# A change to a kernel

A Trainium2 kernel in raw Bass. Each change is traced through the code before it is run; then its result is given, and at the end why.

## The inputs

From the reference program:

~~~python
kernel_name = 'mk_vit_tower_cls_d1_tok_img768_r4_23d01a'
~~~

The reference program's inputs, by name, type and shape:

~~~text
x: float32 [64, 3, 112, 112]
cls_tok: float32 [1, 1, 192]
L0_tok_W: float32 [3840, 192]
L0_tok_b: float32 [192]
L0_tok_gamma: float32 [192]
L0_tok_beta: float32 [192]
L0_attn_Wq: float32 [192, 96]
L0_attn_Wk: float32 [192, 96]
L0_attn_Wv: float32 [192, 192]
L0_attn_Wgk1: float32 [192, 16]
L0_attn_Wgk2: float32 [16, 96]
L0_attn_bgk2: float32 [96]
L0_attn_Wg: float32 [192, 192]
L0_attn_o_norm_w: float32 [16]
L0_attn_Wo: float32 [192, 192]
L0_ffn_f_know: float32 [128, 192, 128]
L0_ffn_r_know: float32 [128, 128, 192]
L0_ffn_W_fk: float32 [192, 64]
L0_ffn_b_fk: float32 [64]
L0_ffn_W_rk: float32 [192, 64]
L0_ffn_b_rk: float32 [64]
L0_ffn_emb_fk: float32 [128, 64]
L0_ffn_emb_rk: float32 [128, 64]
~~~

## The kernel

This version passes the check below. Parts that the changes do not touch are left out, as marked.

~~~python
from contextlib import ExitStack
import numpy as np
import concourse.bass as bass
from concourse import mybir
from concourse.alu_op_type import AluOpType as ALU
ACT = mybir.ActivationFunctionType
F32, BF16 = mybir.dt.float32, mybir.dt.bfloat16
I32, U32, U16 = mybir.dt.int32, mybir.dt.uint32, mybir.dt.uint16
AX = mybir.AxisListType
EXP_LN_SET = 6
B, C, HW, PATCH = 64, 3, 112, 16
GRID = HW // PATCH
NPATCH = GRID * GRID
T = NPATCH + 1
D, KD, H = 192, 96, 12
HK, HV = KD // H, D // H
LR = 16
DH = D // 2
PAIRS = B // 2
ROWS = 2 * T
PROWS = 2 * NPATCH
WIN = PATCH + 2
HALF = WIN // 2
KC = C * WIN
KHI = 64
# ... lines 26 to 29 left out
NTOK = B * T
NTILE = NTOK // 128
NN, R, DS, TOPK = 128, 128, 64, 4
GQ = 4
UNIT = 64
HALVES = ((0, (NTILE + 1) // 2), ((NTILE + 1) // 2, NTILE))
# ... lines 36 to 39 left out
NGH = tuple(groups_of(b - a) for a, b in HALVES)
NG = sum(NGH)
SLOTS = NG * GQ * 128
SH = ((1, 1), (2, 2), (2, 0), (0, 2), (0, 0))
def vit_kernel(nc, x, cls_tok, tok_W, tok_b, tok_gamma, tok_beta, Wq, Wk, Wv, Wgk1, Wgk2, bgk2, Wg,
               o_norm_w, Wo, f_know, r_know, W_fk, b_fk, W_rk, b_rk, emb_fk, emb_rk, out):
    h1_d = nc.dram_tensor("h1_d", [NTOK, D], F32, kind="Internal").ap()
    xs_d = nc.dram_tensor("xs_d", [SLOTS, D], F32, kind="Internal").ap()
    hp_d = nc.dram_tensor("hp_d", [SLOTS, R], F32, kind="Internal").ap()
    hs_d = nc.dram_tensor("hs_d", [SLOTS, R], F32, kind="Internal").ap()
    op_d = nc.dram_tensor("op_d", [SLOTS, D], F32, kind="Internal").ap()
    out_d = out.rearrange("b t d -> (b t) d")
    with ExitStack() as top:
        def sbt(name, shape, dt=F32):
            return top.enter_context(nc.sbuf_tensor(name, shape, dt))
        know = sbt("know", [128, NN * 2 * R])
        ident = sbt("ident", [128, 128])
        mhalf = sbt("mhalf", [128, 1])
        zeros = sbt("zeros", [128, ZW])
        psum = [top.enter_context(nc.psum_tensor(f"bank{i}", [128, 512], F32)) for i in range(8)]
        sems = {}
        def S(name):
            if name not in sems:
                sems[name] = top.enter_context(nc.semaphore(name))
            return sems[name]
        def hold(eng, name, value, who):
            eng.wait_ge(S(name), value)
            eng.sem_inc(S(f"passed_{who}"), 1)
        K = dict(nc=nc, S=S, hold=hold, zeros=zeros, know=know, ident=ident, mhalf=mhalf, psum=psum, h1_d=h1_d, xs_d=xs_d,
                 hp_d=hp_d, hs_d=hs_d, op_d=op_d, out_d=out_d)
        part1(K, x, cls_tok, tok_W, tok_b, tok_gamma, tok_beta, Wq, Wk, Wv, Wgk1, Wgk2, bgk2, Wg, o_norm_w, Wo,
              f_know)
        part2(K, f_know, r_know, W_fk, b_fk, W_rk, b_rk, emb_fk, emb_rk)
# ... lines 73 to 78 stand in the diff
    flat = dst.rearrange("(p r) d -> p (r d)", p=128)
    eng.dma_start(flat[:, bass.ds(at * ZW, n * ZW)].rearrange("p (n m) -> p n m", n=n),
                  zeros[:, :].unsqueeze(1).to_broadcast([128, n, ZW])).then_inc(S("zeroed"), 16)
def part1(K, x, cls_tok, tok_W, tok_b, tok_gamma, tok_beta, Wq, Wk, Wv, Wgk1, Wgk2, bgk2, Wg, o_norm_w, Wo,
          f_know):
    nc, know, ident, mhalf, psum, zeros = (K[k] for k in ("nc", "know", "ident", "mhalf", "psum", "zeros"))
    h1_d, xs_d = K["h1_d"], K["xs_d"]
    with ExitStack() as ctx:
        def sb(name, shape, dt=F32):
            return ctx.enter_context(nc.sbuf_tensor(name, shape, dt))
        S, hold = K["S"], K["hold"]
        tail0 = TAIL * 2 * R
        h_res = know[:, tail0:tail0 + PAIRS * D].rearrange("p (i d) -> p i d", d=D)
        gate = know[0:DH, tail0 + PAIRS * D:tail0 + PAIRS * (D + 2 * ROWS)].rearrange("p (i k c) -> p i k c", k=2, c=ROWS)
        stage = know[:, 0:5 * HALF * D].rearrange("p (s v e) -> p s v e", s=5, v=HALF)
# ... lines 94 to 96 left out
        wq = sb("wq", [DH, 2, KD]); wk = sb("wk", [DH, 2, KD])
        wgk = sb("wgk", [DH, 2, KD]); wgk1T = sb("wgk1T", [LR, 2, DH])
        wgk1 = sb("wgk1", [DH, 2, LR]); wgk2 = sb("wgk2", [LR, KD])
        wv = sb("wv", [DH, 2, D]); wg = sb("wg", [DH, 2, D]); wo = sb("wo", [DH, 2, D])
        onw = sb("onw", [DH, 1]); bgk = sb("bgk", [KD, 1])
# ... lines 102 to 118 left out
        ps_tok, ps_T, ps_qkg, ps_vg, ps_sa, ps_sb, ps_o, ps_wo = psum
        block = ctx.enter_context(nc.Block())
        N, DEPTH = PAIRS, 5
        T0 = 6
        def ticks(eng, body):
            for t in range(T0):
                body(t, t % 2, lambda d, t=t: 0 <= t - d < N, t)
            with eng.Fori(0, (N - 2 - T0) // 2) as j:
                for u in range(2):
                    body(T0 + u + 2 * j, u, lambda d: True, T0)
            for t in range(N - 2, N + DEPTH):
# ... lines 130 to 148 stand in the diff
                    src = xr[:, :, bass.ds(i * 2 + b, 1), :, :]
                    for c in range(C):
                        p = c * WIN
                        eng.dma_start(raw[p + 1:p + 17, u, b, :, 1:1 + HW], src[c, :, 0]).then_inc(S(f"rows{u}"), 16)
                    eng.dma_start(raw[0:KC:WIN, u, b, 1:GRID, 1:1 + HW],
# ... lines 154 to 163 stand in the diff
            with eng.Fori(0, NCHUNK) as j:
                for u in range(2):
                    hold(eng, "img", 4 * j + 2 * u + 2, "sp")
                    load_rows(2 * j + 2 + u, u)
                    if u == 0:
                        for half in range(2):
                            eng.dma_start(know[0:DH, bass.ds(j * (KCH * 2 * R), KCH * 2 * R)].rearrange(
                                              "p (n k r) -> p n k r", k=2, r=R)[:, :, half, :],
                                          f_know[bass.ds(j * KCH, KCH), half * DH:(half + 1) * DH, :].rearrange("n p r -> p n r")
                                          ).then_inc(S("know_in"), 16)
# ... lines 174 to 190 stand in the diff
            eng.memset(causal[:, :], 0.0).then_inc(S("cst"), 1)
# ... lines 192 to 203 left out
                                  pattern=[[step, tile.shape[1]]], channel_multiplier=channel).then_inc(S("masks"), 1)
# ... lines 205 to 218 left out
            def tick(t, u, has, first):
                if has(0):
                    eng.wait_ge(S("ve0"), t + 1)
                    power(rs0[0:PROWS, :], ve[0:PROWS, 0:1], 1, "rs0")
                    eng.wait_ge(S("ve1"), t + 1)
                    power(rs1[0:ROWS, :], ve[0:ROWS, 1:2], 1, "rs1")
                if has(1):
                    i = t - 1
                    eng.wait_ge(S("qt"), i + 1)
                    if first >= 3:
                        eng.wait_ge(S("scores"), i - 1)
                    for b in range(2):
                        eng.tensor_tensor(qx[:, 1 - u, b, :, :], qt[:, b, :].unsqueeze(1).to_broadcast([KD, H, T]),
                                          headm[:, :].unsqueeze(2).to_broadcast([KD, H, T]),
                                          ALU.mult).then_inc(S("qx"), 1)
            ticks(eng, tick)
        @block.scalar
        def _(eng):
# ... lines 237 to 252 stand in the diff
                    if reused:
                        hold(eng, "tok", i - 1, "act")
                eng.activation(img[half * KHI:half * KHI + KC, u, :, :, 0:XW - HALF],
                               raw[:, u, :, :, half * HALF:half * HALF + XW - HALF], ACT.Copy).then_inc(S("img"), 1)
# ... lines 257 to 263 stand in the diff
                    if first >= 2:
                        eng.wait_ge(S("proj"), i)
                    src = ps_T[0:DH, 0:2 * ROWS].rearrange("p (k c) -> p k c", k=2)
                    eng.activation(hnT[:, :, :, 0:NPATCH], src[:, :, 0:PROWS].rearrange("p k (b t) -> p k b t", b=2),
                                   ACT.Copy).then_inc(S("hnT"), 1)
                    eng.activation(hnT[:, :, :, NPATCH], src[:, :, PROWS:ROWS], ACT.Copy).then_inc(S("hnT"), 1)
                if has(-1):
                    spread(t + 1, 1 - u, 0, first >= 1)
# ... lines 272 to 277 stand in the diff
                    eng.activation(zz[:, :], gk, ACT.Identity, bias=bgk[:, 0:1]).then_inc(S("zz"), 1)
# ... lines 279 to 329 left out
            ticks(eng, tick)
        @block.vector
# ... lines 332 to 351 stand in the diff
                hold(eng, f"st{l}", i + 1, "dve")
                eng.bn_aggr(mv[0:rows, l, :], st6[0:rows, l, :]).then_inc(S(f"mv{l}"), 1)
            def variance(rows, l, i):
                eng.wait_ge(S(f"mv{l}"), i + 1)
# ... lines 356 to 361 stand in the diff
                if has(4):
                    eng.wait_ge(S("rs_est"), n + 1)
                    eng.tensor_tensor(rs_sq[:, :], rs_est[:, :], rs_est[:, :], ALU.mult).then_inc(S("newton"), 1)
# ... lines 365 to 483 left out
                if has(2):
# ... lines 485 to 488 left out
                    for n, bank in enumerate((ps_sa, ps_sb)):
                        eng.tensor_tensor(att[:, u, 6 * n:6 * n + 6, :],
                                          bank[:, 0:300].rearrange("p (h t) -> p h t", h=6),
                                          causal[:, :].unsqueeze(1).to_broadcast([128, 6, T]),
                                          ALU.mult).then_inc(S("att"), 1)
# ... lines 494 to 500 stand in the diff
            eng.wait_ge(S("wgk"), 1)
            for k in range(2):
# ... lines 503 to 508 stand in the diff
                    eng.wait_ge(S("img"), 2 * i + 2)
                    if first >= 1:
                        eng.wait_ge(S("s0"), i)
                    for v in range(HALF):
                        lhs = img[:, u, :, :, :].rearrange("p b y w -> p (b y w)")[:, v:v + PATCH * (PROWS - 1) + 1:PATCH]
                        last = eng.matmul(ps_tok[0:PROWS, 0:D], lhs, weff[:, v, :], start=(v == 0), stop=(v == HALF - 1))
                    last.then_inc(S("tok"), 1)
                if has(1):
# ... lines 517 to 522 left out
                    for k in range(2):
                        last = eng.transpose(ps_T[0:DH, k * ROWS:(k + 1) * ROWS], xn[:, k * DH:(k + 1) * DH],
                                             ident[0:ROWS, 0:ROWS])
                    last.then_inc(S("T1"), 1)
# ... lines 527 to 532 stand in the diff
                        last = eng.matmul(ps_wo[0:ROWS, 0:D], oT[:, 1 - u, k, :], wo[:, k, :], start=(k == 0), stop=(k == 1))
                    last.then_inc(S("wo"), 1)
                if has(1):
                    i = t - 1
                    eng.wait_ge(S("hnT"), 2 * i + 2)
# ... lines 538 to 543 stand in the diff
                                              start=(k == 0), stop=(k == 1))
                    last.then_inc(S("gkps"), 1)
# ... lines 546 to 587 left out
def part2(K, f_know, r_know, W_fk, b_fk, W_rk, b_rk, emb_fk, emb_rk):
    nc, S, hold, know, ident, mhalf, psum, zeros = (
        K[k] for k in ("nc", "S", "hold", "know", "ident", "mhalf", "psum", "zeros"))
    h1_d, out_d = K["h1_d"], K["out_d"]
    sorted_in = (K["xs_d"], K["hs_d"])
    sorted_out = (K["hp_d"], K["op_d"])
    width_in, width_out = (D, R), (R, D)
    UG = GQ * 128 // UNIT
    NU = NG * UG
    HU = tuple(g * UG // 2 for g in NGH)
    MID = HALVES[1][0]
    IDX, EXPS, ZS, REC = 0, 8, 16, 18
    with ExitStack() as ctx:
        def sb(name, shape, dt=F32):
            return ctx.enter_context(nc.sbuf_tensor(name, shape, dt))
        h1c = sb("h1c", [128, NTILE, D]); hn2 = sb("hn2", [128, NTILE, D])
        rank = sb("rank", [128, NTILE, 2 * NN], U16)
# ... lines 605 to 611 left out
        before = sb("before", [128, 128], BF16)
        upto = sb("upto", [128, 128], BF16)
        onesf = sb("onesf", [128, NN])
        st6 = sb("st6b", [128, 6]); mv = sb("mvb", [128, 2]); ve = sb("veb", [128, 1]); rs = sb("rsb", [128, 1])
        xn2 = sb("xn2", [128, D]); hT2 = sb("hT2", [DH, 2, 128]); qT = sb("qT", [2 * DS, 128])
        lg = sb("lg", [128, 2, NN]); m8 = sb("m8", [128, 2, 8]); i8 = sb("i8", [128, 2, 8], U32)
        negm = sb("negm", [128, 2]); junk = sb("junk", [128, NN])
        oh = sb("oh", [128, TOPK, 2, NN], BF16)
        se = sb("se", [128, NTILE, 2]); zs = sb("zs", [128, NTILE, 2]); rw = sb("rw", [128, NTILE, 2])
# ... lines 621 to 627 stand in the diff
        rows_out = sb("rows_out", [128, 2, D])
# ... lines 629 to 656 stand in the diff
            c = b + 2 * GQ * width_out[r]
            return (free[:, 0:a].rearrange("p (u q d) -> p u q d", u=2, q=GQ),
                    free[:, a:b].rearrange("p (u c) -> p u c", u=2),
# ... lines 660 to 673 left out
        def kept_products(r, part, v, eo):
            w = width_out[r]
            for half in range(2):
# ... lines 677 to 681 left out
                else:
                    for q in (2 * part, 2 * part + 1):
                        bank, at = product_place(r, 2 * q + half, v)
                        yield eo[rows, v, q, :], bank[rows, at:at + w]
        def group_rows(dram, g):
# ... lines 687 to 693 stand in the diff
                              ).then_inc(S("know2"), 16)
            total = SLOTS * R // 128 // ZW
# ... lines 696 to 700 left out
            for r in range(2):
                rows_scattered(r, MID)
                def tick(t, u, has, first, r=r):
                    if has(0):
                        if first >= 2:
                            hold(eng, f"xTp{r}", t - 1, "sp")
                        eng.dma_start(buffers[r][0][:, u, :, :], group_rows(sorted_in[r], t)).then_inc(S(f"rows_in{r}{u}"), 16)
# ... lines 708 to 722 left out
        def _(eng):
# ... lines 724 to 736 left out
                              pattern=[[-1, 128]], channel_multiplier=1).then_inc(S("cst2"), 1)
# ... lines 738 to 749 stand in the diff
                for j in range(TOPK):
                    eng.indirect_dma_start(
                        out=dram, out_offset=bass.IndirectOffsetOnAxis(ap=posI[:, r, u, j:j + 1], axis=0),
                        in_=rows_out[:, u, 0:width], in_offset=None).then_inc(S(f"scat{r}{u}"), 16)
            def half_of(dram, first):
                return dram if first >= MID else dram[0:NGH[0] * GQ * 128, :]
            def gather(u, dram, width, sem):
                for j in range(TOPK):
                    eng.indirect_dma_start(
                        out=got[:, u, j, 0:width], out_offset=None, in_=dram,
# ... lines 760 to 767 stand in the diff
                    eng.wait_ge(S(f"rows_out{r}{u}"), 16 * (groups // 2))
            products_out(0, NGH[0])
            def tick(t, u, has, first):
                if has(0):
                    hold(eng, "gpos", t + 1, "pool")
                    if first >= 2:
                        hold(eng, "mix", 4 * (t - 1), "pool")
                    gather(u, half_of(sorted_out[0], first), R, "gath")
                if has(2):
                    scatter(1, u, t - 1, 4 * (t - 1), "mix", sorted_in[1], R)
            ticks(eng, tick, 2, at_mid=lambda: products_out(0, NG))
            products_out(1, NGH[0])
            def tick(t, u, has, first):
                if has(0):
                    hold(eng, "gpos", N + t + 1, "pool")
                    if first >= 2:
                        hold(eng, "ymix", 4 * (t - 1), "pool")
                    gather(u, half_of(sorted_out[1], first), D, "gathy")
            ticks(eng, tick, 0, at_mid=lambda: products_out(1, NG))
        @block.scalar
        def _(eng):
# ... lines 789 to 803 left out
            def tick(t, u, has, first):
# ... lines 805 to 829 left out
                if has(2):
# ... lines 831 to 835 left out
                    eng.activation(lg[:, :, :], psum[1][:, 0:2 * NN].rearrange("p (r n) -> p r n", r=2),
                                   ACT.Copy).then_inc(S("lg"), 1)
                if has(1):
                    i = t - 1
                    eng.wait_ge(S("qp"), i + 1)
# ... lines 841 to 848 stand in the diff
                wide = GQ * 128 * (2 if r == 0 else 1) // 2
                def tick(t, u, has, first, r=r, xT=xT, eo=eo, kd=kd, wide=wide):
                    if has(0):
                        eng.wait_ge(S(f"xTp{r}"), t + 1)
                        if first >= 2:
                            eng.wait_ge(S(f"prod{r}"), 2 * (t - 1))
                        for c in range(2):
                            eng.activation(xT[0:kd, u, c * wide:(c + 1) * wide], psum[c][0:kd, 0:wide],
                                           ACT.Copy).then_inc(S(f"xT{r}"), 1)
                    if has(1):
                        g, v = t - 1, 1 - u
                        if first >= 3:
                            eng.wait_ge(S(f"rows_out{r}{v}"), (g // 2) * 16 if isinstance(g, int) else (g - v) * 8)
                        for part in range(2):
                            eng.wait_ge(S(f"prod{r}"), 2 * g + part + 1)
                            for dst, src in kept_products(r, part, v, eo):
                                eng.activation(dst, src, ACT.Copy).then_inc(S(f"eo{r}"), 1)
                        hold(eng, f"eo{r}", COPIES[r] * (g + 1), "act")
                        eng.dma_start(group_rows(sorted_out[r], g), eo[:, 1 - u, :, :]).then_inc(S(f"rows_out{r}{1 - u}"), 16)
                ticks(eng, tick, 1, NG, G0, NGH[0])
        @block.vector
        def _(eng):
# ... lines 871 to 877 left out
            eng.reciprocal(enr[:, :], einv[:, :]).then_inc(S("einv"), 1)
            eng.wait_ge(S("einv"), 2)
# ... lines 880 to 888 stand in the diff
                    hold(eng, "lg", i + 1, "dve")
                    if first >= 4:
                        hold(eng, "e4", 2 * i, "dve")
# ... lines 892 to 901 left out
                    eng.tensor_scalar(ve[:, :], mv[:, 1:2], EPS, None, ALU.add).then_inc(S("veb"), 1)
# ... lines 903 to 917 left out
                if has(3):
# ... lines 919 to 921 left out
                    for r in range(2):
                        for j in range(TOPK):
                            eng.tensor_scalar(oh[:, j, r, :], colb[:, :], rec[:, IDX + 4 * r + j:IDX + 4 * r + j + 1],
# ... lines 925 to 992 stand in the diff
                    eng.wait_ge(S("pj"), 4 * (N * r + i))
                eng.tensor_tensor(ro[:, :], rank[:, i, r * NN:(r + 1) * NN], off[:, int(first >= MID), r, :],
                                  ALU.add).then_inc(S("ro"), 1)
                eng.wait_ge(S("ro"), N * r + i + 1)
                for j in range(TOPK):
                    eng.scalar_tensor_tensor(out=pjs[:, j, :], in0=col[:, :],
                                             scalar=recs[:, i, IDX + 4 * r + j:IDX + 4 * r + j + 1], in1=ro[:, :],
                                             op0=ALU.is_equal, op1=ALU.mult,
                                             accum_out=posf[:, j:j + 1]).then_inc(S("pj"), 1)
                eng.wait_ge(S("pj"), 4 * (N * r + i + 1))
                eng.tensor_copy(posI[:, r, u, :], posf[:, :]).then_inc(S(f"pos{r}"), 1)
# ... lines 1004 to 1016 stand in the diff
            eng.tensor_copy(gposI[:, 0, :], pos_all[:, 0, 0, :]).then_inc(S("gpos"), 1)
            def tick(t, u, has, first):
# ... lines 1019 to 1043 left out
            def tick(t, u, has, first):
                v = 1 - u
                if has(1):
                    i = t - 1
                    tiles_done("gathy", i, v)
                    for j in range(TOPK):
                        if j or first >= 2:
                            eng.wait_ge(S("ymix"), 4 * i + j)
                        dst = res[:, i, :] if j == TOPK - 1 else acc[:, j, :]
                        src = res[:, i, :] if j == 0 else acc[:, j - 1, :]
                        eng.scalar_tensor_tensor(out=dst, in0=got[:, v, j, :], scalar=wts[:, i, 1, j:j + 1],
                                                 in1=src, op0=ALU.mult, op1=ALU.add).then_inc(S("ymix"), 1)
                if has(-1):
                    eng.tensor_copy(gposI[:, v, :], pos_all[:, t + 1, 1, :]).then_inc(S("gpos"), 1)
            ticks(eng, tick, 1, lead=2)
        @block.tensor
        def _(eng):
# ... lines 1061 to 1066 left out
            def tick(t, u, has, first):
# ... lines 1068 to 1092 left out
                if has(1):
# ... lines 1094 to 1096 left out
                        eng.wait_ge(S("qT"), i)
# ... lines 1098 to 1116 stand in the diff
                    eng.wait_ge(S("know2"), 32)
# ... lines 1118 to 1121 left out
                wo = width_out[r]
                xg, xT, eo = buffers[r]
                def tick(t, u, has, first, r=r, kd=kd, nk=nk, wo=wo, xg=xg, xT=xT):
# ... lines 1125 to 1136 left out
                    if has(1):
# ... lines 1138 to 1141 left out
                        for part in range(2):
# ... lines 1143 to 1146 left out
                            for n in range(part * UG // 2, (part + 1) * UG // 2):
                                bank, col0 = product_place(r, n, v)
                                for k in range(nk):
                                    at = (n // 2 * nk + k) * 128
                                    last = eng.matmul(bank[:, col0:col0 + wo], xT[0:kd, v, at:at + 128],
# ... lines 1152 to 1158 stand in the diff
        "L0_ffn_b_rk", "L0_ffn_emb_fk", "L0_ffn_emb_rk"]
_OUTS = [((B, T, D), "float32")]
# ... lines 1161 to 1178 left out
~~~

## The check

Each version is built for the chip and then run in the instruction-level simulator with its race detector on. The run must end, and the outputs must be finite and agree with the reference within bounds. A version can fail by a data race, a semaphore race, a deadlock, NaN or inf, wrong values, a read of memory that it has not written, or a refusal by the build. The simulator fills memory that was never written with NaN and refuses most reads of bytes that still belong to an earlier tile.

## Change 1, to the kernel above

~~~diff
--- before.py
+++ after.py
@@ -73,6 +73,7 @@
 NCHUNK = (PAIRS - 2) // 2
 ZW = 256
 KCH = 5
+LD_FIRST, LD_LATE, LD_WO = 6, 5, 7
 NMASK = 9
 TAIL = NCHUNK * KCH
 def clear(eng, S, zeros, dst, at, n):
@@ -130,19 +131,17 @@
                 body(t, t % 2, lambda d, t=t: 0 <= t - d < N, t)
         @block.sync
         def _(eng):
-            eng.wait_ge(S("cleared"), 1)
-            n = 0
-            for s, (u0, v0) in enumerate(SH):
+            def load_window(n):
+                eng.wait_ge(S("cleared"), n + 1)
+                u0, v0 = SH[n]
                 for c in range(C):
-                    wsrc = tok_W[(s * C + c) * PATCH * PATCH:(s * C + c + 1) * PATCH * PATCH, :].rearrange(
+                    wsrc = tok_W[(n * C + c) * PATCH * PATCH:(n * C + c + 1) * PATCH * PATCH, :].rearrange(
                         "(i j) e -> i j e", j=PATCH)
                     nlo = HALF - v0
                     p = c * WIN + u0
-                    eng.dma_start(stage[p:p + PATCH, s, v0:HALF, :], wsrc[:, 0:nlo, :]).then_inc(S("w_in"), 16)
-                    eng.dma_start(stage[KHI + p:KHI + p + PATCH, s, 0:PATCH - nlo, :],
-                                  wsrc[:, nlo:PATCH, :]).then_inc(S("w_in"), 16)
-                    n += 2
-            assert n == 30
+                    eng.dma_start(stage[p:p + PATCH, n, v0:HALF, :], wsrc[:, 0:nlo, :]).then_inc(S(f"w_in{n}"), 16)
+                    eng.dma_start(stage[KHI + p:KHI + p + PATCH, n, 0:PATCH - nlo, :],
+                                  wsrc[:, nlo:PATCH, :]).then_inc(S(f"w_in{n}"), 16)
             xr = x.rearrange("b c (y u) w -> c u b y w", u=PATCH)
             def load_rows(i, u):
                 for b in range(2):
@@ -154,10 +153,13 @@
                                   src[:, PATCH - 1, 0, 0:GRID - 1, :]).then_inc(S(f"rows{u}"), 16)
                     eng.dma_start(raw[WIN - 1:KC:WIN, u, b, 0:GRID - 1, 1:1 + HW],
                                   src[:, 0, 0, 1:GRID, :]).then_inc(S(f"rows{u}"), 16)
+            for n in range(4):
+                load_window(n)
             eng.wait_ge(S("img_clear"), 1)
             load_rows(0, 0)
+            load_window(4)
             load_rows(1, 1)
-            eng.wait_ge(S("weff_done"), 1)
+            eng.wait_ge(S("wsum"), 4)
             eng.wait_ge(S("cst"), 9)
             total = SLOTS * D // 128 // ZW
             per = total // NCHUNK
@@ -174,17 +176,19 @@
                     else:
                         clear(eng, S, zeros, xs_d, j * per, per)
             clear(eng, S, zeros, xs_d, NCHUNK * per, total - NCHUNK * per)
-            eng.wait_ge(S("h1"), N)
             h1v = h1_d.rearrange("(i b t) d -> b t i d", b=2, t=T)
-            for b in range(2):
-                eng.dma_start(h1v[b, 1:T], h_res[b * NPATCH:(b + 1) * NPATCH, :, :]).then_inc(S("h1_out"), 16)
-                eng.dma_start(h1v[b, 0:1], h_res[PROWS + b:PROWS + b + 1, :, :]).then_inc(S("h1_out"), 16)
-            eng.wait_ge(S("h1_out"), 64)
+            for i0, i1 in ((0, N - 4), (N - 4, N)):
+                hold(eng, "h1", i1, "sp")
+                for b in range(2):
+                    eng.dma_start(h1v[b, 1:T, i0:i1], h_res[b * NPATCH:(b + 1) * NPATCH, i0:i1, :]).then_inc(S("h1_out"), 16)
+                    eng.dma_start(h1v[b, 0:1, i0:i1], h_res[PROWS + b:PROWS + b + 1, i0:i1, :]).then_inc(S("h1_out"), 16)
+            eng.wait_ge(S("h1_out"), 128)
             eng.wait_ge(S("know_in"), 32 * NCHUNK)
             eng.wait_ge(S("zeroed"), 16 * NCHUNK + 16)
         @block.gpsimd
         def _(eng):
-            eng.memset(know[:, 0:5 * HALF * D], 0.0).then_inc(S("cleared"), 1)
+            for n in range(5):
+                eng.memset(stage[:, n, :, :], 0.0).then_inc(S("cleared"), 1)
             eng.memset(zeros[:, :], 0.0).then_inc(S("cst"), 1)
             eng.memset(mhalf[:, :], -0.5).then_inc(S("cst"), 1)
             eng.memset(ident[:, :], 0.0).then_inc(S("cst"), 1)
@@ -237,16 +241,12 @@
             eng.add_instruction(mybir.InstLoadActFuncSet(name=nc.get_next_instruction_name(),
                                                          act_func_set_id=EXP_LN_SET, ins=[], outs=[]))
             rowv = lambda v: v.rearrange("(o n) -> o n", o=1)
+            eng.dma_start(wgk1[:, :, :], Wgk1.rearrange("(k p) n -> p k n", p=DH)).then_inc(S("ld"), 16)
+            eng.dma_start(wgk2[:, :], Wgk2).then_inc(S("ld"), 16)
             for dst, src in ((tokb, tok_b), (gam, tok_gamma), (bet, tok_beta)):
                 eng.dma_start(dst[:, :], rowv(src).to_broadcast([128, D])).then_inc(S("ld"), 16)
             eng.dma_start(h_res[PROWS:ROWS, :, :],
                           cls_tok.rearrange("a b d -> a (b d)").unsqueeze(1).to_broadcast([2, PAIRS, D])).then_inc(S("ld"), 16)
-            for dst, src in ((wq, Wq), (wk, Wk), (wv, Wv), (wg, Wg), (wo, Wo), (wgk1, Wgk1)):
-                eng.dma_start(dst[:, :, :], src.rearrange("(k p) n -> p k n", p=DH)).then_inc(S("ld"), 16)
-            eng.dma_start(wgk2[:, :], Wgk2).then_inc(S("ld"), 16)
-            eng.dma_start(bgk[:, :], bgk2.rearrange("(p o) -> p o", o=1)).then_inc(S("ld"), 16)
-            for h in range(KD // HV):
-                eng.dma_start(onw[h * HV:(h + 1) * HV, :], o_norm_w.rearrange("(p o) -> p o", o=1)).then_inc(S("ld"), 16)
             def spread(i, u, half, reused):
                 if half == 0:
                     hold(eng, f"rows{u}", 160 + (i // 2 * 160 if isinstance(i, int) else (i - u) * 80), "act")
@@ -257,7 +257,16 @@
             eng.wait_ge(S("img_clear"), 2)
             for half in range(2):
                 spread(0, 0, half, False)
-            def tick(t, u, has, first):
+            eng.wait_ge(S("w_in4"), 96)
+            for dst, src in ((wq, Wq), (wk, Wk), (wv, Wv), (wg, Wg)):
+                eng.dma_start(dst[:, :, :], src.rearrange("(k p) n -> p k n", p=DH)).then_inc(S("ld_late"), 16)
+            eng.dma_start(bgk[:, :], bgk2.rearrange("(p o) -> p o", o=1)).then_inc(S("ld_late"), 16)
+            def tick(t, u, has, first):
+                if first == 2:
+                    eng.dma_start(wo[:, :, :], Wo.rearrange("(k p) n -> p k n", p=DH)).then_inc(S("ld_wo"), 16)
+                    for h in range(KD // HV):
+                        eng.dma_start(onw[h * HV:(h + 1) * HV, :], o_norm_w.rearrange("(p o) -> p o", o=1)
+                                      ).then_inc(S("ld_wo"), 16)
                 if has(1):
                     i = t - 1
                     eng.wait_ge(S("T1"), i + 1)
@@ -272,6 +281,8 @@
                 if has(1):
                     i = t - 1
                     gk = ps_qkg[0:KD, 2 * ROWS:3 * ROWS]
+                    if first == 1:
+                        eng.wait_ge(S("ld_late"), 16 * LD_LATE)
                     eng.wait_ge(S("gkps"), i + 1)
                     if first >= 2:
                         eng.wait_ge(S("mz"), i)
@@ -332,20 +343,17 @@
         def _(eng):
             eng.memset(raw[:, :, :, :, :], 0.0).then_inc(S("img_clear"), 1)
             eng.memset(img[32:KHI, :, :, :, :], 0.0).then_inc(S("img_clear"), 1)
-            eng.wait_ge(S("w_in"), 480)
+            eng.wait_ge(S("wgkps"), 1)
+            eng.tensor_copy(wgk1T[:, :, :], ps_T[0:LR, 0:D].rearrange("p (k c) -> p k c", k=2)).then_inc(S("wgk"), 1)
+            eng.wait_ge(S("wgkps"), 2)
+            eng.tensor_copy(wgk[:, :, :], ps_T[0:DH, 0:2 * KD].rearrange("p (k c) -> p k c", k=2)).then_inc(S("wgk"), 1)
+            eng.wait_ge(S("w_in0"), 96)
             for n in range(4):
+                eng.wait_ge(S(f"w_in{n + 1}"), 96)
                 a = stage[0:KHI + KC, 0] if n == 0 else weff[:, :, :]
                 if n:
                     eng.wait_ge(S("wsum"), n)
                 eng.tensor_tensor(weff[:, :, :], a, stage[0:KHI + KC, n + 1], ALU.add).then_inc(S("wsum"), 1)
-            eng.wait_ge(S("wsum"), 4)
-            eng.wait_ge(S("ld"), 16 * 18)
-            eng.wait_ge(S("masks"), NMASK)
-            eng.tensor_scalar(wo[:, :, :], wo[:, :, :], onw[:, 0:1], None, ALU.mult).then_inc(S("weff_done"), 1)
-            eng.wait_ge(S("wgkps"), 1)
-            eng.tensor_copy(wgk1T[:, :, :], ps_T[0:LR, 0:D].rearrange("p (k c) -> p k c", k=2)).then_inc(S("wgk"), 1)
-            eng.wait_ge(S("wgkps"), 2)
-            eng.tensor_copy(wgk[:, :, :], ps_T[0:DH, 0:2 * KD].rearrange("p (k c) -> p k c", k=2)).then_inc(S("wgk"), 1)
             def bn(src, rows, l, i):
                 eng.bn_stats(st6[0:rows, l, :], src).then_inc(S(f"st{l}"), 1)
             def aggregate(rows, l, i):
@@ -356,6 +364,12 @@
                 eng.tensor_scalar(ve[0:rows, l:l + 1], mv[0:rows, l, 1:2], EPS, None, ALU.add).then_inc(S(f"ve{l}"), 1)
             def tick(t, u, has, first):
                 new, gk, n, w = t, t - 1, t - 4, t - 5
+                if first == 0:
+                    eng.wait_ge(S("ld"), 16 * LD_FIRST)
+                    eng.wait_ge(S("masks"), NMASK)
+                if first == 4:
+                    eng.wait_ge(S("ld_wo"), 16 * LD_WO)
+                    eng.tensor_scalar(wo[:, :, :], wo[:, :, :], onw[:, 0:1], None, ALU.mult).then_inc(S("wo_scaled"), 1)
                 if has(0):
                     eng.wait_ge(S("tok"), new + 1)
                     eng.tensor_tensor(s0[0:PROWS, :], ps_tok[0:PROWS, 0:D], tokb[0:PROWS, :], ALU.add).then_inc(S("s0"), 1)
@@ -494,7 +508,8 @@
             ticks(eng, tick)
         @block.tensor
         def _(eng):
-            eng.wait_ge(S("weff_done"), 1)
+            eng.wait_ge(S("masks"), NMASK)
+            eng.wait_ge(S("ld"), 16 * LD_FIRST)
             for k in range(2):
                 last = eng.transpose(ps_T[0:LR, k * DH:(k + 1) * DH], wgk1[:, k, :], ident[0:DH, 0:DH])
             last.then_inc(S("wgkps"), 1)
@@ -503,6 +518,7 @@
                 last = eng.matmul(ps_T[0:DH, k * KD:(k + 1) * KD], wgk1T[:, k, :], wgk2[:, :], start=True, stop=True)
             last.then_inc(S("wgkps"), 1)
             eng.wait_ge(S("wgk"), 2)
+            eng.wait_ge(S("wsum"), 4)
             def tick(t, u, has, first):
                 if has(0):
                     i = t
@@ -527,6 +543,8 @@
                 if has(5):
                     i = t - 5
                     eng.wait_ge(S("oT"), 2 * i + 2)
+                    if first == 5:
+                        eng.wait_ge(S("wo_scaled"), 1)
                     if first >= 6:
                         eng.wait_ge(S("h1"), i)
                     for k in range(2):
@@ -538,6 +556,8 @@
                     if first >= 2:
                         eng.wait_ge(S("qt"), i)
                         eng.wait_ge(S("kt"), i)
+                    if first == 1:
+                        eng.wait_ge(S("ld_late"), 16 * LD_LATE)
                     for slot, w in ((2, wgk), (1, wk), (0, wq)):
                         for k in range(2):
                             last = eng.matmul(ps_qkg[0:KD, slot * ROWS:(slot + 1) * ROWS], w[:, k, :], hnT[:, k, :, 0:T],
@@ -621,7 +641,7 @@
         wts = sb("wts", [128, NTILE, 2, TOPK])
         off = sb("off", [128, 2, 2, NN])
         eidc = sb("eidc", [128, 2, 2, 2]); eid = sb("eid", [1, 2, NU], I32)
-        cI = sb("cI", [128, 2, 2, NN], I32)
+        cI = sb("cI", [128, 2, NN], I32); cbase = sb("cbase", [128, 2, NN])
         ro = sb("ro", [128, NN]); pj = sb("pj", [128, NN]); posf = sb("posf", [128, TOPK])
         posI = sb("posI", [128, 2, 2, TOPK], I32); pos_all = sb("pos_all", [128, NTILE, 2, TOPK], I32)
         gposI = sb("gposI", [128, 2, TOPK], I32)
@@ -629,28 +649,32 @@
         pjs = sb("pjs", [128, TOPK, NN])
         block = ctx.enter_context(nc.Block())
         N, T0 = NTILE, 5
+        def alone(body, lo, hi, n0, n1):
+            for t in range(lo, hi):
+                body(t, t % 2, lambda d, t=t: n0 <= t - d < n1, t)
+        def looped(eng, body, lo, hi):
+            assert (hi - lo) % 2 == 0
+            with eng.Fori(0, (hi - lo) // 2) as j:
+                for u in range(2):
+                    body(lo + u + 2 * j, (lo + u) % 2, lambda d: True, lo)
         def ticks(eng, body, depth, n=N, t0=T0, mid=MID, at_mid=None, lead=0):
-            def alone(lo, hi):
-                for t in range(lo, hi):
-                    body(t, t % 2, lambda d, t=t: 0 <= t - d < n, t)
-            def looped(lo, hi):
-                with eng.Fori(0, (hi - lo) // 2) as j:
-                    for u in range(2):
-                        body(lo + u + 2 * j, (lo + u) % 2, lambda d: True, lo)
-            alone(0, t0)
-            looped(t0, mid)
+            alone(body, 0, t0, 0, n)
+            looped(eng, body, t0, mid)
             if at_mid is not None:
                 at_mid()
-            looped(mid, n - lead)
-            alone(n - lead, n + depth)
+            looped(eng, body, mid, n - lead)
+            alone(body, n - lead, n + depth, 0, n)
+        def router_ticks(eng, body, h, depth=4):
+            lo, hi = HALVES[h]
+            start = lo + depth + (hi - lo - depth) % 2
+            alone(body, lo, start, lo, hi)
+            looped(eng, body, start, hi)
+            alone(body, hi, hi + depth, lo, hi)
         G0 = 4
-        ORDER_STEPS = 23
+        eid_banks = ((1, 2), (3, 5))
+        ORDER_STEPS = 13
+        sort_place = (hn2[:, MID:, :].rearrange("p n d -> p (n d)"), hn2[:, 0:MID, :].rearrange("p n d -> p (n d)"))
         free = h1c[:, :, :].rearrange("p n d -> p (n d)")
-        per_half = lambda n: free[:, n * 4 * NN:(n + 1) * 4 * NN].rearrange("p (h r n) -> p h r n", h=2, r=2)
-        cnt, ntl, incl, off0 = (per_half(n) for n in range(4))
-        cbase = free[:, 16 * NN:18 * NN]
-        cA0 = free[:, 18 * NN:20 * NN]
-        adj = free[:, 20 * NN:22 * NN].rearrange("p (r n) -> p r n", r=2)
         def loop_buffers(r):
             a = 2 * GQ * width_in[r]
             b = a + 2 * GQ * 128 * (2 if r == 0 else 1)
@@ -687,7 +711,10 @@
             return dram[bass.ds(g * (GQ * 128), GQ * 128), :].rearrange("(q p) d -> p q d", p=128)
         @block.sync
         def _(eng):
-            eng.dma_start(h1c[:, :, :], h1_d.rearrange("(n p) d -> p n d", p=128)).then_inc(S("h1c"), 16)
+            for a, b in ((0, 4), (4, N)):
+                eng.dma_start(h1c[:, a:b, :], h1_d[a * 128:b * 128, :].rearrange("(n p) d -> p n d", p=128)
+                              ).then_inc(S(f"h1c{int(a > 0)}"), 16)
+            eng.wait_ge(S("ld2"), 96)
             for half in range(2):
                 eng.dma_start(know[0:DH, TAIL * 2 * R:].rearrange("p (n k r) -> p n k r", k=2, r=R)[:, :, half, :],
                               f_know[TAIL:NN, half * DH:(half + 1) * DH, :].rearrange("n p r -> p n r")
@@ -738,12 +765,9 @@
             eng.wait_ge(S("cst2"), 9)
             eng.wait_ge(S("ess"), 2)
             eng.tensor_tensor(enr[:, :], ess[:, :], phalf[:, :], ALU.pow).then_inc(S("enr"), 1)
-            def tick(t, u, has, first):
-                if has(0):
-                    eng.wait_ge(S("veb"), t + 1)
-                    eng.tensor_tensor(rs[:, :], ve[:, :], mhalf[:, 0:1], ALU.pow).then_inc(S("rsb"), 1)
-            ticks(eng, tick, 2)
-            eng.wait_ge(S("ordered"), 1)
+            def inverse_deviation(t):
+                eng.wait_ge(S("veb"), t + 1)
+                eng.tensor_tensor(rs[:, :], ve[:, :], mhalf[:, 0:1], ALU.pow).then_inc(S("rsb"), 1)
             def scatter(r, u, n_pos, n_rows, row_sem, dram, width):
                 hold(eng, f"pos{r}", n_pos, "pool")
                 hold(eng, row_sem, n_rows, "pool")
@@ -760,8 +784,18 @@
                         in_offset=bass.IndirectOffsetOnAxis(ap=gposI[:, u, j:j + 1], axis=0)).then_inc(S(f"{sem}{u}"), 16)
             def tick(t, u, has, first):
                 if has(0):
-                    scatter(0, u, t + 1, t + 1, "staged", sorted_in[0], D)
-            ticks(eng, tick, 0)
+                    inverse_deviation(t)
+            router_ticks(eng, tick, 0)
+            def tick(t, u, has, first):
+                if has(0):
+                    inverse_deviation(t)
+                i = t - MID - 1
+                if 0 <= first - MID - 1 < MID:
+                    scatter(0, (first + u + first - MID - 1) % 2, i + 1, i + 1, "staged", sorted_in[0], D)
+            router_ticks(eng, tick, 1)
+            def tick(t, u, has, first):
+                scatter(0, u, t + 1, t + 1, "staged", sorted_in[0], D)
+            looped(eng, tick, MID, N)
             eng.wait_ge(S("zeroed"), 16 * (NCHUNK + 1 + 4))
             def products_out(r, groups):
                 for u in range(2):
@@ -841,8 +875,8 @@
                     if first >= 2:
                         eng.wait_ge(S("lgp"), i)
                     eng.activation(qT[:, :], psum[3][:, 0:128], ACT.Identity, bias=bcat[:, 0:1]).then_inc(S("qT"), 1)
-            ticks(eng, tick, 4)
-            eng.wait_ge(S("ordered"), 1)
+            for h in range(2):
+                router_ticks(eng, tick, h)
             for r in range(2):
                 xT, eo = buffers[r][1:]
                 kd = DH if r == 0 else 128
@@ -880,9 +914,11 @@
             for r in range(2):
                 eng.tensor_scalar(emb[:, r, :], emb[:, r, :], enr[:, r:r + 1], None, ALU.mult).then_inc(S("einv"), 1)
             eng.wait_ge(S("cst3"), 3)
-            eng.wait_ge(S("h1c"), 16)
+            eng.wait_ge(S("h1c0"), 16)
             def tick(t, u, has, first):
                 i = t - 3
+                if first == 4 and has(0):
+                    eng.wait_ge(S("h1c1"), 16)
                 if has(0):
                     eng.bn_stats(st6[:, :], h1c[:, t, :]).then_inc(S("stb"), 1)
                 if has(3):
@@ -925,68 +961,64 @@
                                               None, ALU.is_equal).then_inc(S("oh"), 1)
                     eng.wait_ge(S("e4"), 2 * i + 2)
                     eng.tensor_copy(recs[:, i, :], rec[:, :]).then_inc(S("recs"), 1)
-            ticks(eng, tick, 4)
-            eng.wait_ge(S("recs"), N)
-            e_all = recs[:, :, EXPS:EXPS + 8].rearrange("p n (r j) -> p n r j", r=2)
-            eng.tensor_reduce(se[:, :, :], e_all, AX.X, ALU.add).then_inc(S("w"), 1)
-            eng.wait_ge(S("w"), 1)
-            eng.scalar_tensor_tensor(out=zs[:, :, :], in0=recs[:, :, ZS:REC], scalar=1e-8, in1=se[:, :, :],
-                                     op0=ALU.mult, op1=ALU.add).then_inc(S("w"), 1)
-            eng.wait_ge(S("w"), 2)
-            eng.reciprocal(rw[:, :, :], zs[:, :, :]).then_inc(S("w"), 1)
-            eng.wait_ge(S("w"), 3)
-            for r in range(2):
-                eng.tensor_tensor(wts[:, :, r, :], e_all[:, :, r, :],
-                                  rw[:, :, r:r + 1].to_broadcast([128, N, TOPK]), ALU.mult).then_inc(S("w"), 1)
-            eng.wait_ge(S("ranku"), N)
-            eng.wait_ge(S("rank"), N)
+            route = tick
+            router_ticks(eng, route, 0)
             n = 0
             def step(ins):
                 nonlocal n
                 ins.then_inc(S("ord"), 1)
                 n += 1
-            step(eng.tensor_copy(cA0[0:1, :], rank[0:1, MID, :]))
-            eng.wait_ge(S("countp"), 1)
-            step(eng.tensor_copy(cbase, psum[1][:, 0:2 * NN]))
-            eng.wait_ge(S("ord"), n)
-            step(eng.tensor_copy(cnt[:, 0, :, :], cbase.rearrange("p (r n) -> p r n", r=2)))
-            step(eng.tensor_tensor(cnt[:, 1, :, :].rearrange("p r n -> p (r n)"), psum[0][:, 0:2 * NN], cbase, ALU.subtract))
-            step(eng.tensor_scalar(adj, cbase.rearrange("p (r n) -> p r n", r=2), -1.0, float(NGH[0] * GQ * 128),
-                                   ALU.mult, ALU.add))
-            eng.wait_ge(S("ord"), n)
-            flat = lambda x: x.rearrange("p h r n -> p (h r n)")
-            step(eng.tensor_scalar(flat(cI[:, :, :, :]), flat(cnt), float(UNIT - 1), None, ALU.add))
-            eng.wait_ge(S("ord"), n)
-            step(eng.tensor_scalar(flat(cI[:, :, :, :]), flat(cI[:, :, :, :]), UNIT.bit_length() - 1, None,
-                                   ALU.logical_shift_right))
-            eng.wait_ge(S("ord"), n)
-            step(eng.tensor_copy(flat(ntl), flat(cI[:, :, :, :])))
-            eng.wait_ge(S("ord"), n)
-            for h in range(2):
+            def sort(h):
+                place = lambda m: sort_place[h][:, m * 2 * NN:(m + 1) * 2 * NN].rearrange("p (r n) -> p r n", r=2)
+                cnt, ntl, incl, off0, adj = (place(m) for m in range(5))
+                flat = lambda x: x.rearrange("p r n -> p (r n)")
+                total = psum[0][:, 0:2 * NN]
+                eng.wait_ge(S("ranku"), HALVES[h][1])
+                eng.wait_ge(S("rank"), HALVES[h][1])
+                if h == 0:
+                    step(eng.tensor_copy(flat(cbase[:, :, :]), total))
+                    step(eng.tensor_copy(flat(cnt), total))
+                else:
+                    step(eng.tensor_tensor(flat(cnt), total, flat(cbase[:, :, :]), ALU.subtract))
+                    step(eng.tensor_scalar(flat(adj), flat(cbase[:, :, :]), -1.0, float(NGH[0] * GQ * 128),
+                                           ALU.mult, ALU.add))
+                eng.wait_ge(S("ord"), n)
+                step(eng.tensor_scalar(flat(cI[:, :, :]), flat(cnt), float(UNIT - 1), None, ALU.add))
+                eng.wait_ge(S("ord"), n)
+                step(eng.tensor_scalar(flat(cI[:, :, :]), flat(cI[:, :, :]), UNIT.bit_length() - 1, None,
+                                       ALU.logical_shift_right))
+                eng.wait_ge(S("ord"), n)
+                step(eng.tensor_copy(flat(ntl), flat(cI[:, :, :])))
+                eng.wait_ge(S("ord"), n)
                 for r in range(2):
-                    step(eng.tensor_tensor_scan(incl[:, h, r, :], onesf[:, :], ntl[:, h, r, :], 0.0, ALU.mult, ALU.add))
-            eng.wait_ge(S("ord"), n)
-            step(eng.tensor_tensor(flat(off0), flat(incl), flat(ntl), ALU.subtract))
-            eng.wait_ge(S("ord"), n)
-            step(eng.tensor_scalar(off[:, 0, :, :], off0[:, 0, :, :], float(UNIT), None, ALU.mult))
-            step(eng.scalar_tensor_tensor(out=off[:, 1, :, :], in0=off0[:, 1, :, :], scalar=float(UNIT), in1=adj,
-                                          op0=ALU.mult, op1=ALU.add))
-            for h in range(2):
+                    step(eng.tensor_tensor_scan(incl[:, r, :], onesf[:, :], ntl[:, r, :], 0.0, ALU.mult, ALU.add))
+                eng.wait_ge(S("ord"), n)
+                step(eng.tensor_tensor(flat(off0), flat(incl), flat(ntl), ALU.subtract))
+                eng.wait_ge(S("ord"), n)
+                if h == 0:
+                    step(eng.tensor_scalar(off[:, h, :, :], off0, float(UNIT), None, ALU.mult))
+                else:
+                    step(eng.scalar_tensor_tensor(out=off[:, h, :, :], in0=off0, scalar=float(UNIT), in1=adj,
+                                                  op0=ALU.mult, op1=ALU.add))
                 for r in range(2):
                     for c in range(2):
                         eng.wait_ge(S("ord"), n)
-                        step(eng.scalar_tensor_tensor(out=pj[0:HU[h], :], in0=incl[0:HU[h], h, r, :],
+                        step(eng.scalar_tensor_tensor(out=pj[0:HU[h], :], in0=incl[0:HU[h], r, :],
                                                       scalar=row[0:HU[h], h, c:c + 1], in1=onesf[0:HU[h], :],
                                                       op0=ALU.is_le, op1=ALU.mult,
                                                       accum_out=eidc[0:HU[h], h, r, c:c + 1]))
-            assert n == ORDER_STEPS
-            eng.wait_ge(S("eidp"), 1)
-            for r in range(2):
-                eng.tensor_scalar(eid[:, r, :], psum[1 + r][0:1, 0:NU], float(NN - 1), None,
-                                  ALU.min).then_inc(S("eid"), 1)
-            eng.wait_ge(S("eid"), 2)
-            eng.sem_inc(S("ordered"), 1)
-            eng.wait_ge(S("w"), 5)
+                assert n == ORDER_STEPS * (h + 1)
+                eng.wait_ge(S("ord"), n)
+            def neurons(h):
+                at = h * NGH[0] * UG
+                eng.wait_ge(S("eidp"), h + 1)
+                for r in range(2):
+                    eng.tensor_scalar(eid[:, r, at:at + 2 * HU[h]], psum[eid_banks[h][r]][0:1, 0:2 * HU[h]],
+                                      float(NN - 1), None, ALU.min).then_inc(S("eid"), 1)
+                eng.wait_ge(S("eid"), 2 * h + 2)
+                eng.sem_inc(S("ordered"), 1)
+            sort(0)
+            neurons(0)
             def positions(r, i, u, first):
                 if r or first >= 1:
                     eng.wait_ge(S("ro"), N * r + i)
@@ -1004,13 +1036,32 @@
                 eng.tensor_copy(pos_all[:, i, r, :], posf[:, :]).then_inc(S("pall"), 1)
             def tiles_done(name, i, u):
                 eng.wait_ge(S(f"{name}{u}"), 64 * (i // 2) + 64 if isinstance(i, int) else (i - u) * 32 + 64)
-            def tick(t, u, has, first):
-                if has(0):
-                    if first >= 2:
-                        tiles_done("scat0", t - 2, u)
-                    eng.tensor_copy(rows_out[:, u, :], hn2[:, t, :]).then_inc(S("staged"), 1)
-                    positions(0, t, u, first)
-            ticks(eng, tick, 0)
+            def place(i, u, first):
+                if first >= 2:
+                    tiles_done("scat0", i - 2, u)
+                eng.tensor_copy(rows_out[:, u, :], hn2[:, i, :]).then_inc(S("staged"), 1)
+                positions(0, i, u, first)
+            def tick(t, u, has, first):
+                route(t, u, has, first)
+                if 0 <= first - MID < MID:
+                    place(t - MID, (u + MID) % 2, first - MID)
+            router_ticks(eng, tick, 1)
+            sort(1)
+            looped(eng, lambda t, u, has, first: place(t, u, first), MID, N)
+            neurons(1)
+            eng.wait_ge(S("recs"), N)
+            e_all = recs[:, :, EXPS:EXPS + 8].rearrange("p n (r j) -> p n r j", r=2)
+            eng.tensor_reduce(se[:, :, :], e_all, AX.X, ALU.add).then_inc(S("w"), 1)
+            eng.wait_ge(S("w"), 1)
+            eng.scalar_tensor_tensor(out=zs[:, :, :], in0=recs[:, :, ZS:REC], scalar=1e-8, in1=se[:, :, :],
+                                     op0=ALU.mult, op1=ALU.add).then_inc(S("w"), 1)
+            eng.wait_ge(S("w"), 2)
+            eng.reciprocal(rw[:, :, :], zs[:, :, :]).then_inc(S("w"), 1)
+            eng.wait_ge(S("w"), 3)
+            for r in range(2):
+                eng.tensor_tensor(wts[:, :, r, :], e_all[:, :, r, :],
+                                  rw[:, :, r:r + 1].to_broadcast([128, N, TOPK]), ALU.mult).then_inc(S("w"), 1)
+            eng.wait_ge(S("w"), 5)
             for u in range(2):
                 tiles_done("scat0", N - 2 + (N - u) % 2, u)
             eng.wait_ge(S("pall"), N)
@@ -1098,19 +1149,17 @@
                     for k in range(2):
                         last = eng.matmul(psum[3][:, 0:128], wcat[:, k, :], hT2[:, k, :], start=(k == 0), stop=(k == 1))
                     last.then_inc(S("qp"), 1)
-            ticks(eng, tick, 4)
-            eng.wait_ge(S("ord"), 1)
-            eng.wait_ge(S("lg"), N)
-            eng.matmul(psum[1][:, 0:2 * NN], onesf[0:1, :], cA0[0:1, :], start=True, stop=True).then_inc(S("countp"), 1)
-            eng.wait_ge(S("ord"), ORDER_STEPS)
-            for r in range(2):
-                for h in range(2):
+            def neurons(h):
+                eng.wait_ge(S("ord"), ORDER_STEPS * (h + 1))
+                for r in range(2):
                     for c in range(2):
-                        at = h * NGH[0] * UG + c * HU[h]
-                        last = eng.matmul(psum[1 + r][0:1, at:at + HU[h]], eidc[0:HU[h], h, r, c:c + 1],
-                                          ident[0:HU[h], 0:HU[h]], start=True, stop=True)
-            last.then_inc(S("eidp"), 1)
-            eng.wait_ge(S("ordered"), 1)
+                        last = eng.matmul(psum[eid_banks[h][r]][0:1, c * HU[h]:(c + 1) * HU[h]],
+                                          eidc[0:HU[h], h, r, c:c + 1], ident[0:HU[h], 0:HU[h]], start=True, stop=True)
+                last.then_inc(S("eidp"), 1)
+                eng.wait_ge(S("ordered"), h + 1)
+            router_ticks(eng, tick, 0)
+            neurons(0)
+            router_ticks(eng, tick, 1)
             regs = [eng.alloc_register(f"neuron{q}") for q in range(UG)]
             for r in range(2):
                 if r == 0:
@@ -1152,7 +1201,7 @@
                                                       know[0:kd, bass.ds(vals[n] * (nk * wo) + k * wo, wo)],
                                                       start=(k == 0), stop=(k == nk - 1))
                             last.then_inc(S(f"prod{r}"), 1)
-                ticks(eng, tick, 1, NG, G0, NGH[0])
+                ticks(eng, tick, 1, NG, G0, NGH[0], (lambda: neurons(1)) if r == 0 else None)
 _INS = ["x", "cls_tok", "L0_tok_W", "L0_tok_b", "L0_tok_gamma", "L0_tok_beta", "L0_attn_Wq", "L0_attn_Wk",
         "L0_attn_Wv", "L0_attn_Wgk1", "L0_attn_Wgk2", "L0_attn_bgk2", "L0_attn_Wg", "L0_attn_o_norm_w",
         "L0_attn_Wo", "L0_ffn_f_know", "L0_ffn_r_know", "L0_ffn_W_fk", "L0_ffn_b_fk", "L0_ffn_W_rk",
~~~

### Trace

1. Hunks in order.
 - `LD_FIRST, LD_LATE, LD_WO`: constants.
 - sync, part 1: `load_window(n)`, one semaphore `w_in{n}` per window, `cleared` counted per window, `wsum` in place of `weff_done`.
 - sync tail: `h1_out` in two slices, total 128.
 - gpsimd: five memsets of `stage`.
 - scalar: `ld` split into `ld`, `ld_late`, `ld_wo`.
 - vector: `wgk` copies moved ahead of the `weff` sums; `wo` scaled at tick 4.
 - tensor: waits on `masks`, `ld`, `wsum`, `wo_scaled`, `ld_late`.
 - part 2 allocation: `cI` halved, `cbase` added.
 - `router_ticks`, `looped`, `alone`, `eid_banks`, `sort_place`.
 - sync: `h1c` in two loads and a wait on `ld2`.
 - gpsimd: scatter inside the second router half.
 - scalar: router in halves, no `ordered` wait.
 - vector: `sort(h)`, `neurons(h)`, `place`.
 - tensor: `neurons(h)`, the second one at the middle of product loop r=0.

2. Windows. Each `load_window(n)` issues 3 x 2 DMAs, 96 on `w_in{n}`. It waits `cleared >= n+1`, and gpsimd clears `stage[:, n]` in order. Vector waits `w_in0`, then `w_in{n+1}` before adding stage n+1. Sync overwrites `know` from column 0 only after `wsum >= 4`, the last stage read. Closed.

3. Counts. `ld`: wgk1, wgk2, three broadcasts and cls make 6. `ld_late`: wq, wk, wv, wg, bgk make 5. `ld_wo`: wo plus 96/16 = 6 copies of onw make 7. All equal their constants, so each wait is for the full total.

4. First uses. Tensor waits `masks` and `ld` before transposing `wgk1` with `ident`. Vector waits `ld` at `first == 0`. Tensor waits `ld_late` at tick 1 before the q/k/gk matmuls, and scalar waits it before `bgk`. Vector scales `wo` at tick 4 after `ld_wo`, and tensor waits `wo_scaled` at tick 5, the first `has(5)`. With T0 = 6 each `first ==` case is met once.

5. Can the start deadlock? Vector now waits `wgkps` before the window sums. Beyond vector's own first copy (`wgk` 1), tensor needs only `masks` and `ld` for that. Scalar issues `ld` before any wait, and vector gives `img_clear` first. Scalar's wait for `w_in4` needs sync, which needs `cleared` and `img_clear 1`. Among the printed waits there is no cycle.

6. h1 slices. N = 32: `hold(h1, 28)`, four DMAs, `hold(h1, 32)`, four more, 128 in all. Later residual writes touch i >= 28, not the first slice. Closed.

7. Router ranges. NTILE = 25, MID = 13. h=0: start = 0+4+1 = 5; alone 0..4, loop 5..12 (8 trips), alone 13..16 with tiles below 13. h=1: start = 13+4+0 = 17; alone 13..16, loop 17..24, alone 25..28. In the loop, t-4 = 13 at the first trip, so `has` being True is right. `h1c1` is waited at t = 4, the first tile of the second load; tiles 0 to 3 come under `h1c0`.

8. `place(t - MID, (u + MID) % 2, first - MID)`: t=13 gives i=0, slot 0; the loop gives 4..11; t=25 gives i=12, slot 0; t=26 is excluded by `< MID`. The later loop does 13..24 with slots t%2. All 25 tiles, once each. Offsets use `off[:, 0]` for first <= 12 and `off[:, 1]` for 13.

9. Pool scatter: i = t-14. t=14: (14+0+0)%2 = 0. t=17 with first 17, u=1: (17+1+3)%2 = 1, i=3. t=18: (17+0+3)%2 = 0, i=4. t=26: i=12, slot 0; t=27 is excluded. Slots match `place`. Is there a cycle? Pool's scatter of i needs `place(i)`, done at vector tick i+13, one tick earlier. Vector's `place(i)` needs scatter i-2, at Pool tick i+12. That Pool tick needs `veb` i+13, which vector's route gave at tick i+12. No cycle.

10. Read of `recs[:, i]` in `positions` without the old wait on `recs`: tiles 0 to 12 are copied by tick 15, before `sort(0)`, whose `ord` waits are on later Vector instructions. The Trainium skill's VectorE page says that DRAIN alone does not make a same-engine read safe, but a semaphore on an intervening instruction stands here. `rank` is waited to 13 and 25. Tiles 13 to 24 are placed after `sort(1)`. Closed.

11. Sort scratch. 5 x 256 = 1280 floats fit in 12 x 192 = 2304. `sort(0)` uses tiles 13 and up of `hn2`, not yet written by the second route. `sort(1)` uses tiles 0 to 6, whose copies into `rows_out` came earlier, with Vector's waits on its own later `ro` and `pj` increments in between; the scatter reads `rows_out`, not `hn2`. Count of steps: h=0: 2+1+1+1+2+1+1+4 = 13; h=1 has the same 13. `cI` plus `cbase` take 1024 + 1024 bytes per partition, the former 2048.

12. Does `psum[0]` hold the count after 13 tiles? The replaced code took the final total from `psum[0][:, 0:2 * NN]` and waited the same `ranku` and `rank`. Tensor does not add tile 13 until `neurons(0)` has waited `ordered >= 1`, after the sort. The accumulation lines are left out. `neurons(0)` writes banks 1 and 2, leaving bank 0's written bits alone. Bank 1's scalar reads ended before `lg >= 13`, which vector waited.

13. `h1c` reuse. Row loads fill floats 0..1535, tiles 0 to 7, after the first 13 scatters and so after their routes. `xT` reaches float 3583 and `eo` 4607; scalar writes these only after its own second router half, which depends on the routed tiles. The removed `ordered` wait guarded scratch that no longer lies in `free`.

14. `neurons(1)` at the middle of r=0. Vector finishes `place` 13..24 before waiting `eidp 2`; tensor reaches the middle on first-half groups alone; first-half `eid` columns are complete from `ordered 1`. No cycle. The write covers row 0 of banks 3 and 5.

15. Are banks 3 and 5 idle there? The loop from 4 needs `NGH[0]` even, so the last tick is odd, u=1, and it issues products with v=0. Scalar's copies of that group, and perhaps of the group before, may be pending. Transposes use banks 0 and 1. Which banks products take is in `product_place`, left out, as are tensor's waits on `eo`. The Trainium skill's PSUM page says two engines on one bank and quadrant collide, so this stays the open risk. The printed lines show no conflict.

16. `ld2`: six part 2 weight inputs would make 96, and the loads are left out. `know2` still totals 32.

17. Weighing: every printed count, parity and lifetime closes. The riskiest new access is the write of banks 3 and 5 in the middle of the product loop; its guard on the vector side is `eng.wait_ge(S("ord"), ORDER_STEPS * (h + 1))`, and the guard against scalar's copies is unseen. If that fails, it would be a data race. The forecast is a pass.

Verdict before the run: it passes the check (chance of passing: 69 in 100).

### Result

The version failed with a data race.

~~~text
PsumBankConflict: PSUM bank conflict (core 0): PE WRITE(bank0) and the earlier DVE READ(bank0) both use PSUM bank 0, partitions 0-31, and nothing orders them: the earlier instruction is DVE instruction #1603 and engine PE is only synchronized with DVE instructions through #1601.
Prior Instruction I-5100 : DVE TensorTensor wait:S[rank]>=25 out=[dt.float32@hn2_set:[[4800, 128], [1, 256]]] in=[dt.float32@bank0_set:[[512, 128], [1, 256]], dt.float32@cbase_set:[[256, 128], [1, 256]]] op=AluOpType.subtract  update:S[ord]++1
Current Instruction I-6636 :  PE Matmult out=[dt.float32@bank0_set:[[512, 96], [1, 128]]] in=[dt.float32@ident_set:[[128, 128], [1, 128]], dt.float32@h1c_set:[[4800, 128], [1, 96]]] start_tensor_calc=True stop_tensor_calc=True is_transpose=True tile_size=(128, 128) tile_position=(0, 0) 
~~~

## Trying a fix

The message pairs a PE transpose of `h1c` into bank 0, I-6636, with the earlier DVE subtract I-5100 (#1603), which waits `rank` >= 25 and reads bank 0 and `cbase`. That subtract is the first step of `sort(1)`, its only read of `psum[0]`, and takes `ord` to 14. PE is synchronized with DVE only through #1601. Before the change, PE waited `ordered` ahead of its product loop, so after the sort. Now `neurons(0)` waits `ordered` >= 1, which closes only `sort(0)`. After `router_ticks(eng, tick, 1)` PE goes straight to the row transposes; `neurons(1)` comes at the middle. PE must wait for the subtract before the loop, while `neurons(1)` stays where it is. Count 15 is chosen, the count that DVE itself waits for before step 16. Step 14 also follows the `lg` holds, likely covering bank 1.

~~~diff
--- before.py
+++ after.py
@@ -1161,4 +1161,5 @@
             neurons(0)
             router_ticks(eng, tick, 1)
+            eng.wait_ge(S("ord"), ORDER_STEPS + 2)
             regs = [eng.alloc_register(f"neuron{q}") for q in range(UG)]
             for r in range(2):
~~~

`sort(1)` issues its subtract and the `adj` step as `ord` 14 and 15, and neither needs anything from PE's product loop, so the new wait ends and orders the bank 0 read before every row transpose. No space or semaphore is added. The remaining risk is a fault that this one hid: `neurons(1)` writes banks 3 and 5 at the middle, where scalar's copies of products may be pending, and `product_place` is left out. A pass is likelier than not. Chance of passing: 76 in 100.

The patched version passed the check.

The run confirms that ordering PE behind `sort(1)`'s read ends the conflict; the patched version was not run on a chip. The patch cures the fault. Count 14 already covers the subtract; 15 also covers the `adj` step, which reads no PSUM. "Goes straight to" is too strong: `eng.wait_ge(S("know2"), 32)` comes first, without ordering that read. The forecast's pending copies rest on lines that are left out.

## Why change 1 failed

A bank that one engine still has to read may be refilled by another only behind a wait or a barrier that covers that last read. The same holds for any other buffer that one engine reads and another refills; in PSUM, two engines must also be ordered when they touch different bytes of one bank and quadrant. Before the change, PE's `eng.wait_ge(S("ordered"), 1)` ahead of the products was met only after the whole sort.

A chip is exposed too: PE could overwrite the total first, giving wrong counts; in overlap, the Trainium skill's PSUM page states error 1004 and wrong data for the reader.

The trace in hindsight. Step 12 asked about bank 0 but followed it only through `neurons(0)`; no step followed it past `sort(1)`. Step 15 even wrote "Transposes use banks 0 and 1", and used it only to clear banks 3 and 5. Step 13 treated the removed `ordered` wait as a guard for scratch in `free` alone. The printed code shows more: the tensor queue lost its `ordered` wait before the products too, and scalar's `psum[c][0:kd, 0:wide]` for c in 0, 1 shows their first stage filling bank 0. Listing each removed wait with every buffer behind it would have met the fault.

Step 17's "every printed count, parity and lifetime closes" does not stand. The open risk of step 15, banks 3 and 5, is unchanged in the patched version, where the checker found no conflict there; that settles nothing about the chip. The recounts in steps 3, 9 and 11 hold. Step 7's ranges hold too, but its "8 trips" are 8 ticks in 4 trips of `Fori`.

To carry over. When a wait is removed, moved or split over phases, list every buffer the old wait protected on each engine, PSUM banks included, and check that the next writer of each is still ordered after its last read.
